# A change to a kernel

A Trainium2 kernel in raw Bass. Each change is traced through the code before it is run; then its result is given, and at the end why.

## The inputs

From the reference program:

~~~python
kernel_name = 'mk_xattn_seq_d4_seqx_r8_687a22'
~~~

The reference program's inputs, by name, type and shape:

~~~text
x: float32 [4, 256, 256]
ctx_2048: float32 [4, 64, 256]
mask_BxS2_ik0: int32 [4, 64]
mask_BxS2_bf1: bool [4, 64]
L0_xattn_q_w: float32 [256, 256]
L0_xattn_q_b: float32 [256]
L0_xattn_kv_w: float32 [256, 512]
L0_xattn_kv_b: float32 [512]
L0_xattn_out_w: float32 [256, 256]
L0_xattn_out_b: float32 [256]
L0_xattn_postnorm_w: float32 [256]
L0_xattn_mlp_w1: float32 [256, 1024]
L0_xattn_mlp_b1: float32 [1024]
L0_xattn_mlp_w2: float32 [1024, 256]
L0_xattn_mlp_b2: float32 [256]
L1_xattn_ln1_scale: float32 [256]
L1_xattn_ln1_offset: float32 [256]
L1_xattn_wq1: float32 [256, 2048]
L1_xattn_bq1: float32 [2048]
L1_xattn_wk1: float32 [256, 2048]
L1_xattn_bk1: float32 [2048]
L1_xattn_wv1: float32 [256, 2048]
L1_xattn_bv1: float32 [2048]
L1_xattn_wo1: float32 [2048, 256]
L1_xattn_bo1: float32 [256]
L1_xattn_bias_k1: float32 [1, 1, 16, 128]
L1_xattn_bias_v1: float32 [1, 1, 16, 128]
L1_xattn_ln2_scale: float32 [256]
L1_xattn_ln2_offset: float32 [256]
L1_xattn_wq2: float32 [256, 2048]
L1_xattn_bq2: float32 [2048]
L1_xattn_wk2: float32 [256, 2048]
L1_xattn_bk2: float32 [2048]
L1_xattn_wv2: float32 [256, 2048]
L1_xattn_bv2: float32 [2048]
L1_xattn_wo2: float32 [2048, 256]
L1_xattn_bo2: float32 [256]
L1_xattn_bias_k2: float32 [1, 1, 16, 128]
L1_xattn_bias_v2: float32 [1, 1, 16, 128]
L1_xattn_ln_mlp_scale: float32 [256]
L1_xattn_ln_mlp_offset: float32 [256]
L1_xattn_w_fc1: float32 [256, 1024]
L1_xattn_b_fc1: float32 [1024]
L1_xattn_w_fc2: float32 [1024, 256]
L1_xattn_b_fc2: float32 [256]
L2_xattn_ln1_w: float32 [256]
L2_xattn_ln1_b: float32 [256]
L2_xattn_q_w: float32 [256, 256]
L2_xattn_q_b: float32 [256]
L2_xattn_k_w: float32 [256, 256]
L2_xattn_k_b: float32 [256]
L2_xattn_v_w: float32 [256, 256]
L2_xattn_v_b: float32 [256]
L2_xattn_cproj_w: float32 [256, 256]
L2_xattn_cproj_b: float32 [256]
L2_xattn_ln2_w: float32 [256]
L2_xattn_ln2_b: float32 [256]
L2_xattn_fc_w: float32 [256, 1024]
L2_xattn_fc_b: float32 [1024]
L2_xattn_proj_w: float32 [1024, 256]
L2_xattn_proj_b: float32 [256]
L3_xattn_ln1_scale: float32 [256]
L3_xattn_ln1_offset: float32 [256]
L3_xattn_wq1: float32 [256, 2048]
L3_xattn_bq1: float32 [2048]
L3_xattn_wk1: float32 [256, 2048]
L3_xattn_bk1: float32 [2048]
L3_xattn_wv1: float32 [256, 2048]
L3_xattn_bv1: float32 [2048]
L3_xattn_wo1: float32 [2048, 256]
L3_xattn_bo1: float32 [256]
L3_xattn_bias_k1: float32 [1, 1, 16, 128]
L3_xattn_bias_v1: float32 [1, 1, 16, 128]
L3_xattn_ln2_scale: float32 [256]
L3_xattn_ln2_offset: float32 [256]
L3_xattn_wq2: float32 [256, 2048]
L3_xattn_bq2: float32 [2048]
L3_xattn_wk2: float32 [256, 2048]
L3_xattn_bk2: float32 [2048]
L3_xattn_wv2: float32 [256, 2048]
L3_xattn_bv2: float32 [2048]
L3_xattn_wo2: float32 [2048, 256]
L3_xattn_bo2: float32 [256]
L3_xattn_bias_k2: float32 [1, 1, 16, 128]
L3_xattn_bias_v2: float32 [1, 1, 16, 128]
L3_xattn_ln_mlp_scale: float32 [256]
L3_xattn_ln_mlp_offset: float32 [256]
L3_xattn_w_fc1: float32 [256, 1024]
L3_xattn_b_fc1: float32 [1024]
L3_xattn_w_fc2: float32 [1024, 256]
L3_xattn_b_fc2: float32 [256]
~~~

## The kernel

This version passes the check below. Parts that the changes do not touch are left out, as marked.

~~~python
import numpy as np
from contextlib import ExitStack
import concourse.bass as bass
from concourse import mybir
F32 = mybir.dt.float32
F32R = mybir.dt.float32r
I32 = mybir.dt.int32
U8 = mybir.dt.uint8
ACT = mybir.ActivationFunctionType
ALU = mybir.AluOpType
AX = mybir.AxisListType
P = 128
D = 256
DH = D // P
B = 4
S = 256
C = 64
TOK = B * S
TILES = TOK // P
H = 16
PAIRS = H // 2
HD = 16
HK = 128
F = 1024
FT = F // P
# ... lines 26 to 28 left out
WIDTH = 4 * D
RING = 3
# ... lines 31 to 34 left out
for _l, _i in ATTN:
# ... lines 36 to 38 left out
    _col(f"{_l}_ln{_i}_scale", DH)
    _col(f"{_l}_ln{_i}_offset", DH)
for _l in ("L1", "L3"):
    _col(f"{_l}_ln_mlp_scale", DH)
    _col(f"{_l}_ln_mlp_offset", DH)
    _col(f"{_l}_b_fc1", FT)
# ... lines 45 to 51 left out
_col("L0_mlp_b1", FT)
# ... lines 53 to 59 left out
_col("L2_fc_b", FT)
# ... lines 61 to 63 left out
UPDATES = [("L0", TILES), ("M0", B), ("T0", TILES), ("T1", TILES), ("M1", B),
           ("L2", TILES), ("M2", B), ("T2", TILES), ("T3", TILES), ("M3", B)]
def rows_before(phase):
    n = 0
    for name, k in UPDATES:
        if name == phase:
            return n
        n += k
    return n
def norms_before(phase):
    n = 0
    for name, k in UPDATES[1:]:
        if name == phase:
            return n
        n += k
    return n
def build(nc, t):
    ctx = ExitStack()
    with ctx:
# ... lines 83 to 87 left out
        x0 = sb("x0", [P, TILES, D])
        ctxT = sb("ctxT", [P, 2, DH, B * C])
        cols = sb("cols", [P, NCOLS])
        brow = sb("brow", [P, len(ROWS), D])
        ident = sb("ident", [P, P])
# ... lines 93 to 124 left out
        ring = sb("ring", [P, RING, WIDTH])
        wp2 = ring[:, 0:2, :]
        vw2 = ring[:, 2, :].rearrange("p (w d n) -> p w d n", w=2, d=DH)
        w1 = sb("w1", [P, DH, F])
        w2 = sb("w2", [P, FT, D])
# ... lines 130 to 150 left out
        hid = arena[:, 0:4096].rearrange("p (k f n) -> p k f n", k=2, f=FT)
        ps = ctx.enter_context(nc.psum_tensor("ps", [P, 8, 512], F32))
# ... lines 153 to 159 left out
        in_ring = [sem(f"in_ring{i}") for i in range(RING)]
# ... lines 161 to 181 left out
        kv_ps = sem("kv_ps")
        k_ready = sem("k_ready")
        kb_ready = sem("kb_ready")
        v_ready = sem("v_ready")
# ... lines 186 to 193 left out
        z_ready = sem("z_ready")
        zT_ps = sem("zT_ps")
        h_ready = sem("h_ready")
        s_ps = sem("s_ps")
        s_used = sem("s_used")
# ... lines 199 to 205 left out
        rows_done = sem("rows_done")
# ... lines 207 to 212 left out
        var_ready = sem("var_ready")
        rstd_ready = sem("rstd_ready")
        zm_ready = sem("zm_ready")
        zmT_ps = sem("zmT_ps")
        hm_ready = sem("hm_ready")
        f1_ps = sem("f1_ps")
        hid_ready = sem("hid_ready")
# ... lines 220 to 242 left out
        MLPS = {"M0": ("L0", 0), "M1": ("L1", 1), "M2": ("L2", 2), "M3": ("L3", 3)}
        @block.sync
        def _(sp):
# ... lines 246 to 253 left out
            sp.dma_start(ctxT[:, :, :, :], t["ctxT"]).then_inc(in_w0, 16)
# ... lines 255 to 257 left out
            def load_mlp(l):
                if l > 0:
                    sp.wait_ge(rows_done, rows_before(f"M{l - 1}") + B)
                sp.dma_start(w1[:, :, :], t["w1"][l]).then_inc(in_mlp, 16)
                sp.dma_start(w2[:, :, :], t["w2"][l]).then_inc(in_mlp, 16)
            def load_keys(a):
# ... lines 264 to 266 left out
                for h in range(H):
                    n = a * H + h
                    if n >= RING:
                        sp.wait_ge(head_used, n - RING + 1)
                    sp.dma_start(ring[:, n % RING, :], t["heads"][a, h]).then_inc(in_ring[n % RING], 16)
# ... lines 272 to 279 left out
            sp.wait_ge(rows_done, rows_before("M2"))
# ... lines 281 to 283 left out
            for b in range(B):
                sp.wait_ge(rows_done, rows_before("M3") + b + 1)
# ... lines 286 to 288 left out
        def _(pool):
            g = nc.gpsimd
            g.memset(ident[:, :], 0.0).then_inc(pool_set, 1)
# ... lines 292 to 300 left out
            g.affine_select(out=ident[:, :], in_=ident[:, :], compare_op=ALU.not_equal, fill=1.0,
# ... lines 302 to 322 left out
            def keys(a):
                for h in range(H):
                    n = a * H + h
                    if n >= 2:
                        pool.wait_ge(a_ps, n - 1)
                    else:
                        pool.wait_ge(in_vec, 64)
                    l, i = ATTN[a]
                    g.tensor_copy(KT[:, n % 2, B * C:B * C + 1], col(f"{l}_bias_k{i}", h)).then_inc(kb_ready, 1)
# ... lines 332 to 347 left out
            for n in range(TILES):
                add_row(x0, n, "L0_out_b")
            for n in range(4, 2 * B * PAIRS):
                parts(n)
            def power(phase, i, width):
                n, k = norms_before(phase) + i, i % 2
# ... lines 354 to 362 stand in the diff
                        power(f"T{a}", n + 2, 1)
                    pool.wait_ge(rinv_ready, 8 * a + n + 1)
                    pm = prob[:, k, 0:H * C].rearrange("p (h c) -> p h c", h=H)
                    g.tensor_tensor(pm, pm, rinv[:, k, :].unsqueeze(2).broadcast_to([P, H, C]), ALU.mult)
                    pb = prob[:, k, H * C:H * C + H]
                    g.tensor_tensor(pb, pb, rinv[:, k, :], ALU.mult).then_inc(p_ready, 1)
            def mlp_rows(l, name):
                power(f"M{l}", 0, 2)
                power(f"M{l}", 1, 2)
                for b in range(B):
                    if 1 <= b < B - 1:
                        power(f"M{l}", b + 1, 2)
                    for n in (2 * b, 2 * b + 1):
                        if l > 0:
                            pool.wait_ge(zm_ready, l * B + b + 1)
# ... lines 378 to 385 stand in the diff
            power("L2", 0, 1)
            power("L2", 1, 1)
            for n in range(TILES):
                if n + 2 < TILES:
                    power("L2", n + 2, 1)
# ... lines 391 to 398 stand in the diff
        @block.tensor
        def _(pe):
            mm = nc.tensor.matmul
            def project(lo, hi):
                for n in range(lo, hi):
# ... lines 404 to 407 left out
                    if kind == "kc":
                        for d in range(DH):
                            mm(o[:, 0:B * C], wp2[:, d, 512 + i * P:512 + (i + 1) * P], ctxT[:, 0, d, :],
                               start=(d == 0), stop=False)
                        mm(o[:, 0:B * C], e16q[:, :], mask[:, l, :], start=False, stop=True).then_inc(proj_ps, 1)
                    elif kind == "vc":
                        w = vw0 if l == 0 else vw2[:, 0, :, :]
                        for d in range(DH):
                            m = mm(o[:, 0:D], ctxD[:, d, i, :], w[:, d, :], start=(d == 0), stop=(d == 1))
                        m.then_inc(proj_ps, 1)
                    else:
                        rows = kinT[:, :, i // 2, C + (i % 2) * P:C + (i % 2 + 1) * P]
                        for d in range(DH):
                            m = mm(o[:, 0:D], rows[:, d, :], vw0[:, d, :], start=(d == 0), stop=(d == 1))
                        m.then_inc(proj_ps, 1)
            def attend0():
# ... lines 424 to 427 left out
                def spread(n):
                    pair, w = n // 2, n % 2
                    b, r = pair // PAIRS, pair % PAIRS
                    if n >= 1:
                        pe.wait_ge(kq_copied, n)
                    for d in range(DH):
                        if w == 0:
                            mm(ps[:, 7, 0:KEYS0], ws0[:, d, 1, r, :], kinT[:, d, b, :], start=(d == 0), stop=False)
                        else:
                            last = mm(ps[:, 7, 0:S], ws0[:, d, 0, r, :], kinT[:, d, b, C:KEYS0],
                                      start=(d == 0), stop=(d == 1))
                    if w == 0:
                        last = mm(ps[:, 7, 0:C], e48[:, :], mask[:, 0, b * C:(b + 1) * C], start=False, stop=True)
                    last.then_inc(kq_ps, 1)
                def scores(n):
# ... lines 443 to 446 left out
                    for e in range(2):
# ... lines 448 to 451 left out
                        if e == 0:
                            mm(ps[:, j, 0:S], q, lat, start=True, stop=True)
                            mm(ps[:, j, S:KEYS0], q, kc, start=True, stop=True)
                        else:
                            last = mm(ps[:, j, 0:KEYS0], q, KQ[C * e:C * e + C, pair % 3, 0, :], start=True, stop=True)
                    last.then_inc(s0_ps, 1)
                def turn(n):
# ... lines 459 to 462 left out
                    for c in range(5):
                        last = nc.tensor.transpose(ps[:, 4 + c // 3, (c % 3) * P:(c % 3 + 1) * P],
                                                   prob[:, n % 2, c * P:(c + 1) * P], ident[:, :])
                    last.then_inc(t0_ps, 1)
                def values(n):
# ... lines 468 to 474 left out
                    mm(o, pT[:, k, 2, :], VC[:, b, r, :, :].rearrange("p e c -> p (e c)"), start=True, stop=False)
                    for e in range(2):
                        for v in range(2):
                            last = mm(o[:, e * VO:(e + 1) * VO], pT[:, k, 3 * e + v, :], V0[:, 2 * b + v, 2 * r + e, :],
                                      start=False, stop=(e == 1 and v == 1))
                    last.then_inc(pv0_ps, 1)
                def output_turn(g):
                    pe.wait_ge(pv0_used, 2 * PAIRS * (g // 2 + 1))
                    for d in range(DH):
                        last = nc.tensor.transpose(ps[:, 7, d * P:(d + 1) * P], on0[:, g, d * P:(d + 1) * P], ident[:, :])
                    last.then_inc(oT_ps, 1)
                def output(g):
                    k = g % 2
                    pe.wait_ge(oT_ready, g + 1)
                    for d in range(DH):
                        last = mm(ps[:, 7, 256:512], oT[:, k, d, :], ow0[:, d, :], start=(d == 0), stop=(d == 1))
                    last.then_inc(o_ps, 1)
                for n in range(4):
                    spread(n)
                pe.wait_ge(proj_act, act_jobs(NJ0))
                pe.wait_ge(proj_dve, NJ0 // 2)
                for i in range(N + 3):
                    if i < N:
                        scores(i)
                    if i + 4 < 2 * B * PAIRS:
                        if i >= OUT0 and (i - OUT0) % (2 * PAIRS) in (2, 4):
                            g = 2 * ((i - OUT0) // (2 * PAIRS)) + (i - OUT0) % (2 * PAIRS) // 2 - 1
                            pe.wait_ge(rows_done, g + 1)
# ... lines 503 to 505 left out
                        spread(i + 4)
# ... lines 507 to 510 left out
                    if i >= OUT0 and i < N:
                        step = (i - OUT0) % (2 * PAIRS)
                        g = 2 * ((i - OUT0) // (2 * PAIRS)) + step // 2
                        if step in (0, 2):
                            pe.wait_ge(kq_copied, min(i + 5, 2 * B * PAIRS))
                            output_turn(g)
                        if step in (1, 3):
                            pe.wait_ge(kq_copied, min(i + 5, 2 * B * PAIRS))
                            output(g)
                for g in (TILES - 2, TILES - 1):
# ... lines 521 to 542 stand in the diff
                    pe.wait_ge(k_ready, n + 1)
                    pe.wait_ge(kb_ready, n + 1)
                    if n >= 1:
                        pe.wait_ge(a_ready, n)
                    for d in range(DH):
                        mm(ps[:, 2 + d, 0:B * C + 1], w[:, 512 + d * P:512 + (d + 1) * P], KT[:, k, :], start=True, stop=True)
                    mm(ps[0:2, 4, 0:B * C + 1], col(f"{l}_bq{i}", 2 * h, 2), KT[:, k, :], start=True, stop=True).then_inc(a_ps, 1)
                    pe.wait_ge(v_ready, n + 1)
                    if n >= 2:
                        pe.wait_ge(vw_act, n - 1)
                        pe.wait_ge(vw_dve, n - 1)
                    for g in range(2):
                        last = mm(ps[:, 5 + k, g * D:(g + 1) * D], VT[:, k, g * P:(g + 1) * P], w[:, 768:1024],
                                  start=True, stop=True)
# ... lines 557 to 579 stand in the diff
                pe.wait_ge(a_ready, H * (a + 1))
                pe.wait_ge(ones_ready, 1)
                pe.wait_ge(vw_act, H * (a + 1))
                pe.wait_ge(vw_dve, H * (a + 1))
                def scores(g):
                    n, k, b = base + g, g % 2, g // 2
                    pe.wait_ge(h_ready, n + 1)
# ... lines 587 to 592 stand in the diff
                        for d in range(DH):
                            mm(o, hT[:, k, d, 0:P],
                               A[:, d, b // 2, cols_of, sl, :].rearrange("p r s k -> p r (s k)"),
                               start=(d == 0), stop=False)
                        mm(o, ones_r[:, :], cb[:, b // 2, cols_of, sl, :].rearrange("p r s k -> p r (s k)"),
                           start=False, stop=True)
                    for d in range(DH):
                        mm(ps[:, 2, 0:H], hT[:, k, d, 0:P], Ab[:, d, b % 2, :], start=(d == 0), stop=False)
                    mm(ps[:, 2, 0:H], ones_r[:, :], cbb[:, b % 2, :], start=False, stop=True).then_inc(s_ps, 1)
                def turn_p(g):
                    n, k = base + g, g % 2
                    pe.wait_ge(p_ready, 8 * a + g + 1)
                    if n >= 1:
                        pe.wait_ge(pT_act, n)
                    if 8 * a + g >= 1:
                        pe.wait_ge(pT_dve, 8 * a + g)
                    for c in range(PAIRS):
                        nc.tensor.transpose(ps[:, 3 + c // 4, (c % 4) * P:(c % 4 + 1) * P],
                                            prob[:, k, c * P:(c + 1) * P], ident[:, :])
                    nc.tensor.transpose(ps[0:VO, 5, 0:P], prob[:, k, H * C:PN], ident[:, :]).then_inc(pT_ps, 1)
                def output(g):
                    n, k, b = base + g, g % 2, g // 2
                    pe.wait_ge(pT_act, n + 1)
                    pe.wait_ge(pT_dve, 8 * a + g + 1)
                    if g >= 1:
                        pe.wait_ge(rows_done, rows_before(f"T{a}") + g)
# ... lines 619 to 629 stand in the diff
                    if i >= 1:
                        output(i - 1)
            def attend2(seq):
                base = seq * TILES
                pe.wait_ge(rows_done, rows_before("L2"))
# ... lines 635 to 638 left out
                def queries(g):
                    pe.wait_ge(h_ready, base + g + 1)
                    if g >= 1:
                        pe.wait_ge(q_ready, g)
                    for m in range(4):
                        for d in range(DH):
                            last = mm(ps[:, 4, m * P:(m + 1) * P], wp2[:, d, m * P:(m + 1) * P], hT[:, g % 2, d, 0:P],
                                      start=(d == 0), stop=(d == 1))
                    last.then_inc(q_ps, 1)
                def scores(g):
                    k, b = g % 2, g // 2
                    pe.wait_ge(q_ready, g + 1)
                    for h in range(H):
                        j, m = h % 4, h // 4
                        last = mm(ps[:, j, m * C:(m + 1) * C], qT2[32 * j:32 * j + 32, k, m, :],
                                  KC[32 * j:32 * j + 32, m, b * C:(b + 1) * C], start=True, stop=True)
                    last.then_inc(s_ps, 1)
                def turn_p(g):
                    n, k = base + g, g % 2
                    pe.wait_ge(e_ready, n + 1)
                    pe.wait_ge(pT_act, n)
                    for c in range(PAIRS):
                        last = nc.tensor.transpose(ps[:, 5 + c // 4, (c % 4) * P:(c % 4 + 1) * P],
                                                   prob[:, k, c * P:(c + 1) * P], ident[:, :])
                    last.then_inc(pT_ps, 1)
                def values(g):
                    n, k, b = base + g, g % 2, g // 2
                    pe.wait_ge(pT_act, n + 1)
                    for r in range(PAIRS):
                        at = 256 + r % 4 * 2 * VO
                        last = mm(ps[:, r // 4, at:at + 2 * VO], pT[:, k, r, :],
                                  VC[:, b, r, :, :].rearrange("p e c -> p (e c)"), start=True, stop=True)
                    last.then_inc(pv_ps, 1)
                def output(g):
                    pe.wait_ge(oT_ready, TILES + g + 1)
                    for d in range(DH):
                        last = mm(ps[:, 3, 256:512], oT[:, g % 2, d, :], vw2[:, 1, d, :], start=(d == 0), stop=(d == 1))
                    last.then_inc(o_ps, 1)
                def turns(gz, go):
                    if 1 <= gz <= TILES:
                        pe.wait_ge(h_ready, base + gz)
                    if 1 <= go <= TILES:
                        pe.wait_ge(oT_ready, TILES + go)
                    if 0 <= go < TILES:
                        pe.wait_ge(on_ready, go + 1)
                        for d in range(DH):
                            last = nc.tensor.transpose(ps[:, 7, 256 + d * P:256 + (d + 1) * P],
                                                       on[:, go % 2, d * P:(d + 1) * P], ident[:, :])
                        last.then_inc(oT_ps, 1)
                    if gz < TILES:
                        pe.wait_ge(z_ready, base + gz + 1)
                        for d in range(DH):
                            last = nc.tensor.transpose(ps[:, 7, d * P:(d + 1) * P],
                                                       z[:, gz % 2, 0, d * P:(d + 1) * P], ident[:, :])
                        last.then_inc(zT_ps, 1)
# ... lines 694 to 696 left out
                for i in range(TILES + 3):
                    if 1 <= i <= TILES:
                        pe.wait_ge(s_used, base + i)
                    if i >= 3:
                        pe.wait_ge(on_ready, i - 2)
                    if i >= 4:
                        pe.wait_ge(rows_done, rows_before("L2") + i - 3)
# ... lines 704 to 709 left out
                    if 1 <= i <= TILES:
                        turn_p(i - 1)
                    if i + 1 < TILES:
                        queries(i + 1)
                    if i < TILES + 2:
# ... lines 715 to 721 stand in the diff
                    pe.wait_ge(zm_ready, base + b + 1)
                    if b >= 1:
                        pe.wait_ge(hm_ready, base + b)
                    for d in range(DH):
                        for u in range(2):
                            last = nc.tensor.transpose(ps[:, 4, d * 256 + u * P:d * 256 + (u + 1) * P],
                                                       z[:, k, u, d * P:(d + 1) * P], ident[:, :])
                    last.then_inc(zmT_ps, 1)
                def up(b):
                    k = b % 2
                    pe.wait_ge(hm_ready, base + b + 1)
                    for f in range(FT):
                        if b >= 1 and f % 2 == 0:
                            pe.wait_ge(hid_ready, (base + b - 1) * FT + f + 2)
                        for d in range(DH):
                            last = mm(ps[:, f // 2, (f % 2) * 256:(f % 2 + 1) * 256], w1[:, d, f * P:(f + 1) * P],
                                      hT[:, k, d, :], start=(d == 0), stop=(d == 1))
                        last.then_inc(f1_ps, 1)
                def down(b):
                    k = b % 2
                    pe.wait_ge(hid_ready, (base + b + 1) * FT)
                    if b >= 1:
                        pe.wait_ge(rows_done, rows_before(f"M{l}") + b)
                    for u in range(2):
                        for f in range(FT):
                            last = mm(ps[:, 5 + u, 0:D], hid[:, k, f, u * P:(u + 1) * P], w2[:, f, :],
# ... lines 748 to 756 stand in the diff
                        down(i - 1)
            pe.wait_ge(in_act, 16 * 3)
            pe.wait_ge(consts_ready, 1)
            pe.wait_ge(mask_ready, 1)
# ... lines 761 to 776 stand in the diff
            kind, l, i, j = JOBS[n]
            o = ps[:, n % 7, :]
            pre = "L0" if l == 0 else "L2"
            if kind == "kc":
# ... lines 781 to 787 left out
        def _(act):
# ... lines 789 to 841 left out
            def scaled(n, scale, offset):
                k = n % 2
                act.wait_ge(zT_ps, n + 1)
                for d in range(DH):
                    last = a_(hT[:, k, d, 0:P], ps[:, 7, d * P:(d + 1) * P], ACT.Identity,
                              scale=col(scale, d), bias=col(offset, d))
                last.then_inc(h_ready, 1)
            def mlp(l, scale, offset, bias, gelu):
                base = l * B
                def turned(b):
                    k = b % 2
                    act.wait_ge(zmT_ps, base + b + 1)
# ... lines 854 to 858 left out
                for b in range(B):
                    if b >= 2:
                        act.wait_ge(f2_ps, base + b - 1)
                    for f in range(FT):
                        if f % 2 == 0:
                            act.wait_ge(f1_ps, (base + b) * FT + f + 2)
                        a_(hid[:, b % 2, f, :], ps[:, f // 2, (f % 2) * 256:(f % 2 + 1) * 256], gelu,
# ... lines 866 to 874 stand in the diff
                    if step < H:
                        act.wait_ge(kv_ps, n + 1)
                        if n >= 2:
                            act.wait_ge(a_ps, n - 1)
                        a_(KT[:, k, 0:B * C], ps[:, k, 0:B * C], ACT.Identity, bias=col(f"{l}_bk{i}", step))\
                            .then_inc(k_ready, 1)
                        if n >= 2:
# ... lines 882 to 887 stand in the diff
                        a_(VW[C:P, 1 - h % 2:B:2, h // 2, :], ps[C:P, 5 + n % 2, :].rearrange("p (g n) -> p g n", g=2),
                           ACT.Copy).then_inc(vw_act, 1)
# ... lines 890 to 896 stand in the diff
                        act.wait_ge(pT_ps, n + 1)
                        a_(pT[:, k, 0:4, :], ps[:, 3, :].rearrange("p (c n) -> p c n", c=4), ACT.Copy).then_inc(pT_act, 1)
                    if g + 1 < TILES:
                        scaled(base + g + 1, f"{l}_ln{i}_scale", f"{l}_ln{i}_offset")
                    if g < TILES:
                        n, k = base + g, g % 2
                        act.wait_ge(s_used, n + 1)
                        a_(prob[:, k, 0:H * C + H], prob[:, k, 0:H * C + H], ACT.Exp, scale=float(HK) ** -0.5)\
                            .then_inc(e_ready, 1)
            def attend2(seq):
                base = seq * TILES
# ... lines 908 to 910 left out
                scaled(base, "L2_ln1_w", "L2_ln1_b")
                scaled(base + 1, "L2_ln1_w", "L2_ln1_b")
                for i in range(TILES + 2):
                    if 1 <= i <= TILES:
                        n, k = base + i - 1, (i - 1) % 2
                        act.wait_ge(pT_ps, n + 1)
                        for half in range(2):
                            last = a_(pT[:, k, 4 * half:4 * half + 4, :],
                                      ps[:, 5 + half, :].rearrange("p (c n) -> p c n", c=4), ACT.Copy)
                        last.then_inc(pT_act, 1)
                    if i < TILES:
                        n, k = base + i, i % 2
                        act.wait_ge(s_used, n + 1)
                        a_(prob[:, k, 0:H * C], prob[:, k, 0:H * C], ACT.Exp, scale=float(HD) ** -0.5)\
                            .then_inc(e_ready, 1)
                    if i >= 2:
                        if i + 2 < TILES:
                            act.wait_ge(zT_ps, base + i + 3)
                        turned_o(TILES + i - 2, "L2_v_b", 256)
# ... lines 930 to 945 stand in the diff
        def _(dve):
            v = nc.vector
            steps = [0]
# ... lines 949 to 988 left out
            def rows0(g):
                dve.wait_ge(o_ps, g + 1)
                dve.wait_ge(xb_ready, g + 1)
                v.tensor_tensor(x0[:, g, :], ps[:, 7, 256:512], x0[:, g, :], ALU.add).then_inc(rows_done, 1)
            N = TILES * PAIRS
            for i in range(N + 4):
                if i < N:
                    max0(i)
                if i >= 4:
                    normal0(i - 4)
                if 2 <= i < N + 2:
# ... lines 1000 to 1007 stand in the diff
                else:
                    link(v.bn_stats(stat[:, k, u, :], src))
                    link(v.bn_aggr(mv[:, k, u, :], stat[:, k, u, :]))
                return v.tensor_scalar(var[:, k, u:u + 1], mv[:, k, u, 1:2], 1e-6 if rms else 1e-5, None, ALU.add)
            def normalise(dst, src, k, u, rms):
# ... lines 1013 to 1044 stand in the diff
                    dve.wait_ge(a_ps, n + 1)
                    slots = slice(0, 4, 3) if par == 0 else slice(1, 3)
                    for d in range(DH):
                        v.tensor_copy(A[:, d, :, h // 2, slots, :],
                                      ps[:, 2 + d, 0:B * C].rearrange("p (g s k) -> p g s k", g=2, s=2))
                    link(v.tensor_scalar(cb_round[:, :], ps[0:2, 4, 0:B * C + 1], cols[0:2, CBP + 1:CBP + 2], None,
                                         ALU.mult))
                    def parts(dst, lo, hi, fold):
                        return v.scalar_tensor_tensor(dst, fold(ps[0:2, 4, lo:hi]), cols[0:2, CBP:CBP + 1],
                                                      fold(cb_round[:, lo:hi].bitcast(F32)), ALU.mult, ALU.add)
                    for g in range(2):
                        parts(cb[:, g, h // 2, slots, :], 2 * g * C, 2 * (g + 1) * C,
                              lambda ap: ap.rearrange("p (s k) -> p s k", s=2))
                    for e in range(2):
                        at = h ^ e
                        v.tensor_copy(Ab[:, :, e, at:at + 1], ps[:, 2:4, B * C:B * C + 1])
                        last = parts(cbb[:, e, at:at + 1], B * C, B * C + 1, lambda ap: ap)
                    last.then_inc(a_ready, 1)
                    dve.wait_ge(vw_ps, n + 1)
                    v.tensor_copy(VW[0:C, par:B:2, h // 2, :], ps[0:C, 5 + k, :].rearrange("p (g n) -> p g n", g=2))\
                        .then_inc(vw_dve, 1)
                dve.wait_ge(vwb_ps, 2 * a + 1)
                v.tensor_copy(VWb[:, 0, :], ps[0:VO, 7, 0:D]).then_inc(vwb_ready, 1)
                dve.wait_ge(vwb_ps, 2 * a + 2)
                v.tensor_copy(VWb[:, 1, :], ps[0:VO, 0, 0:D]).then_inc(vwb_ready, 1)
            def tile_spread(g):
                spread(x[:, g, :], g % 2, 0, False).then_inc(var_ready, 1)
            def tile_z(phase, n, g):
                k = g % 2
                if n >= 2:
                    dve.wait_ge(zT_ps, n - 1)
                dve.wait_ge(rstd_ready, norms_before(phase) + g + 1)
# ... lines 1077 to 1096 stand in the diff
                        main = ps[:, 0:2, :].rearrange("p q (h c) -> p (q h) c", c=C)
                        pm = prob[:, k, 0:H * C].rearrange("p (h c) -> p h c", h=H)
                        pb = prob[:, k, H * C:H * C + H]
                        link(v.tensor_reduce(mx[:, k, :], main, AX.X, ALU.max))
                        link(v.tensor_tensor(mx2[:, k, :], mx[:, k, :], ps[:, 2, 0:H], ALU.max))
                        v.tensor_tensor(pm, main, mx2[:, k, :].unsqueeze(2).broadcast_to([P, H, C]), ALU.subtract)
                        v.tensor_tensor(pb, ps[:, 2, 0:H], mx2[:, k, :], ALU.subtract).then_inc(s_used, 1)
                        dve.wait_ge(e_ready, n + 1)
                        link(v.tensor_reduce(sm[:, k, :], pm, AX.X, ALU.add))
                        link(v.tensor_tensor(sm[:, k, :], sm[:, k, :], pb, ALU.add))
                        v.reciprocal(rinv[:, k, :], sm[:, k, :]).then_inc(rinv_ready, 1)
                    if g >= 1:
                        dve.wait_ge(o_ps, TILES + base + g)
                        v.tensor_tensor(x[:, g - 1, :], ps[:, 6, 0:D], x[:, g - 1, :], ALU.add).then_inc(rows_done, 1)
            def attend2(seq):
                base = seq * TILES
                dve.wait_ge(rows_done, rows_before("L2"))
# ... lines 1114 to 1121 left out
                def values(g):
                    k = g % 2
                    dve.wait_ge(pv_ps, g + 1)
                    o = ps[:, 0:2, 256:256 + PAIRS * VO].rearrange("p q (h c) -> p q h c", h=PAIRS)
                    rk = rinv[:, k, :].rearrange("p (q h) -> p q h", q=2)
# ... lines 1127 to 1138 stand in the diff
                        dve.wait_ge(s_ps, base + i + 1)
                    if 2 <= i < TILES + 2:
                        values(i - 2)
                    if i < TILES:
                        k = i % 2
                        main = ps[:, 0:4, 0:4 * C].rearrange("p j (m c) -> p j m c", c=C)
                        mj = mx[:, k, :].rearrange("p (j m) -> p j m", j=4)
                        pm = prob[:, k, 0:H * C].rearrange("p (m j c) -> p j m c", m=4, j=4)
# ... lines 1147 to 1152 stand in the diff
                        dve.wait_ge(xb_ready, TILES * XB_AT["L2"] + g + 1)
                        v.tensor_tensor(x[:, g, :], ps[:, 3, 256:512], x[:, g, :], ALU.add).then_inc(rows_done, 1)
                    if i + 1 < TILES:
                        queries(i + 1)
                    if i + 4 < TILES:
                        tile_spread(i + 4)
# ... lines 1159 to 1175 stand in the diff
    return np.ascontiguousarray(np.asarray(w).reshape(-1, P, w.shape[-1]).transpose(1, 0, 2))
def _padded(w):
    out = np.zeros((w.shape[0], H, 32), w.dtype)
    out[:, :, :HD] = w.reshape(w.shape[0], H, HD)
# ... lines 1180 to 1184 left out
def _spread_bias(v, row48):
# ... lines 1186 to 1188 left out
    return out.reshape(PAIRS, P).T
# ... lines 1190 to 1192 left out
def _padded_bias(v, row16):
# ... lines 1194 to 1196 left out
    return out.reshape(4, P).T
def _layout(i):
# ... lines 1199 to 1203 left out
    kinT = _halves(np.ascontiguousarray(kin.reshape(B * KEYS0, D).T)).reshape(P, DH, B, KEYS0)
    cT = np.ascontiguousarray(i["ctx_2048"].reshape(B * C, D).T)
# ... lines 1206 to 1208 left out
    for name, (at, n) in COLS.items():
# ... lines 1210 to 1214 left out
        elif name == "q_parts":
            v = _parts("HHLH")
        elif name == "k_parts":
            v = _parts("HLHH")
        elif "_bq" in name:
            v = np.repeat(i[name].reshape(H, P), 2, axis=0).T
        elif name == "L0_k_b":
            v = _spread_bias(kvb[:, 0], 0.0)
        elif name == "L0_q_b":
            v = _spread_bias(i[name], 1.0)
        elif name == "L0_v_b":
            v = kvb[:, 1].reshape(n, P).T
        elif name == "L2_q_b":
            v = _padded_bias(i[name], 1.0)
        elif name == "L2_k_b":
            v = _padded_bias(i[name], 0.0)
        else:
            v = i[name].reshape(n, P).T
# ... lines 1233 to 1236 left out
    for a, (l, k) in enumerate(ATTN):
        wk = i[f"{l}_wk{k}"].reshape(DH, P, H, HK).transpose(2, 1, 0, 3).reshape(H, P, D)
        wv = i[f"{l}_wv{k}"].reshape(DH, P, H, HK).transpose(2, 1, 0, 3).reshape(H, P, D)
        wqT = i[f"{l}_wq{k}"].T.reshape(H, HK, D)
# ... lines 1241 to 1245 left out
    return {
        "ctxT": np.stack([_halves(cT), _halves(cTs)], axis=1),
# ... lines 1248 to 1281 left out
~~~

## The check

Each version is built for the chip and then run in the instruction-level simulator with its race detector on. The run must end, and the outputs must be finite and agree with the reference within bounds. A version can fail by a data race, a semaphore race, a deadlock, NaN or inf, wrong values, a read of memory that it has not written, or a refusal by the build. The simulator fills memory that was never written with NaN and refuses most reads of bytes that still belong to an earlier tile.

## Change 1, to the kernel above

~~~diff
--- before.py
+++ after.py
@@ -354,9 +354,10 @@
                 pool.wait_ge(var_ready, n + 1)
                 g.tensor_tensor(rstd[:, k, 0:width], var[:, k, 0:width], neg_half[:, 0:width], ALU.pow)\
                     .then_inc(rstd_ready, 1)
-            def tokens(a):
+            def first_norms(a):
                 power(f"T{a}", 0, 1)
                 power(f"T{a}", 1, 1)
+            def tokens(a):
                 for n in range(TILES):
                     k = n % 2
                     if n + 2 < TILES:
@@ -378,8 +379,10 @@
                         add_row(x, n, name)
             pool.wait_ge(xb_ready, TILES)
             mlp_rows(0, "L0_mlp_b2")
+            first_norms(0)
             keys(0)
             tokens(0)
+            first_norms(1)
             keys(1)
             tokens(1)
             mlp_rows(1, "L1_b_fc2")
@@ -391,8 +394,10 @@
                 pool.wait_ge(z_ready, 2 * TILES + n + 1)
                 add_row(x, n, "L2_cproj_b")
             mlp_rows(2, "L2_proj_b")
+            first_norms(2)
             keys(2)
             tokens(2)
+            first_norms(3)
             keys(3)
             tokens(3)
             mlp_rows(3, "L3_b_fc2")
@@ -521,22 +526,29 @@
                     pe.wait_ge(rows_done, g)
                     output_turn(g)
                     output(g)
-            def keys(a):
+            def heads_kv(a, h):
+                n = a * H + h
+                k, w = n % 2, ring[:, n % RING, :]
+                pe.wait_ge(in_ring[n % RING], 16 * (n // RING + 1))
+                if h >= 2:
+                    pe.wait_ge(k_ready, n - 1)
+                    pe.wait_ge(v_ready, n - 1)
+                for d in range(DH):
+                    mm(ps[:, k, 0:B * C], w[:, d * P:(d + 1) * P], ctxT[:, 0, d, :], start=(d == 0), stop=(d == 1))
+                for d in range(DH):
+                    last = mm(ps[:, k, 256:512], w[:, 256 + d * P:256 + (d + 1) * P], ctxT[:, h % 2, d, :],
+                              start=(d == 0), stop=(d == 1))
+                last.then_inc(kv_ps, 1)
+            def turn_z(tile, n):
+                k = tile % 2
+                pe.wait_ge(z_ready, n + 1)
+                if n >= 1:
+                    pe.wait_ge(h_ready, n)
+                for d in range(DH):
+                    last = nc.tensor.transpose(ps[:, 7, d * P:(d + 1) * P], z[:, k, 0, d * P:(d + 1) * P], ident[:, :])
+                last.then_inc(zT_ps, 1)
+            def keys(a, seq):
                 l, i = ATTN[a]
-                pe.wait_ge(rows_done, rows_before(f"T{a}"))
-                def heads_kv(h):
-                    n = a * H + h
-                    k, w = n % 2, ring[:, n % RING, :]
-                    pe.wait_ge(in_ring[n % RING], 16 * (n // RING + 1))
-                    if h >= 2:
-                        pe.wait_ge(k_ready, n - 1)
-                        pe.wait_ge(v_ready, n - 1)
-                    for d in range(DH):
-                        mm(ps[:, k, 0:B * C], w[:, d * P:(d + 1) * P], ctxT[:, 0, d, :], start=(d == 0), stop=(d == 1))
-                    for d in range(DH):
-                        last = mm(ps[:, k, 256:512], w[:, 256 + d * P:256 + (d + 1) * P], ctxT[:, h % 2, d, :],
-                                  start=(d == 0), stop=(d == 1))
-                    last.then_inc(kv_ps, 1)
                 def products(h):
                     n = a * H + h
                     k, w = n % 2, ring[:, n % RING, :]
@@ -557,23 +569,17 @@
                     last.then_inc(vw_ps, 1)
                     if h == 0:
                         pe.wait_ge(in_bv, 16 * (a + 1))
+                        pe.wait_ge(h_ready, seq * TILES + 1)
                     mm(ps[0:VO, 7, 0:D], bvz[:, h, :], w[:, 768:1024], start=(h == 0), stop=False).then_inc(head_used, 1)
-                for step in range(H + 1):
-                    if step < H:
-                        heads_kv(step)
-                    if step >= 1:
-                        products(step - 1)
+                turn_z(0, seq * TILES)
+                pe.wait_ge(rows_done, rows_before(f"T{a}"))
+                for h in range(H):
+                    if h >= 1 and h + 1 < H:
+                        heads_kv(a, h + 1)
+                    products(h)
                 mm(ps[0:VO, 7, 0:D], e16[:, :], bo[:, a, :], start=False, stop=True).then_inc(vwb_ps, 1)
                 pe.wait_ge(vwb_ready, 2 * a + 1)
                 mm(ps[0:VO, 0, 0:D], perm[:, :], VWb[:, 0, :], start=True, stop=True).then_inc(vwb_ps, 1)
-            def turn_z(tile, n):
-                k = tile % 2
-                pe.wait_ge(z_ready, n + 1)
-                if n >= 1:
-                    pe.wait_ge(h_ready, n)
-                for d in range(DH):
-                    last = nc.tensor.transpose(ps[:, 7, d * P:(d + 1) * P], z[:, k, 0, d * P:(d + 1) * P], ident[:, :])
-                last.then_inc(zT_ps, 1)
             def tokens(a, seq):
                 base = seq * TILES
                 pe.wait_ge(vwb_ready, 2 * a + 2)
@@ -587,6 +593,8 @@
                     if g >= 1:
                         pe.wait_ge(s_used, n)
                     for half in range(2):
+                        if half == 1 and g >= 1:
+                            turn_p(g - 1)
                         o = ps[:, half, :]
                         cols_of = slice(4 * half, 4 * half + 4)
                         sl = slice(2 * (b % 2), 2 * (b % 2) + 2)
@@ -619,11 +627,14 @@
                     for c in range(PAIRS):
                         mm(ps[:, 6, 0:D], pT[:, k, c, :], VW[:, b, c, :], start=(c == 0), stop=False)
                     mm(ps[:, 6, 0:D], pT[0:VO, k, 8, :], VWb[:, b % 2, :], start=False, stop=True).then_inc(o_ps, 1)
-                turn_z(0, base)
                 for i in range(TILES + 1):
                     if i < TILES:
                         scores(i)
-                    if i >= 1:
+                    else:
+                        if a % 2 == 0:
+                            pe.wait_ge(s_used, base + TILES)
+                            heads_kv(a + 1, 0)
+                            heads_kv(a + 1, 1)
                         turn_p(i - 1)
                     if i + 1 < TILES:
                         turn_z(i + 1, base + i + 1)
@@ -715,7 +726,6 @@
                         turns(i + 2, i - 2)
             def mlp(l):
                 base = l * B
-                pe.wait_ge(rows_done, rows_before(f"M{l}"))
                 pe.wait_ge(in_mlp, 32 * (l + 1))
                 def turn(b):
                     k = b % 2
@@ -748,9 +758,14 @@
                                       start=(f == 0), stop=(f == FT - 1))
                     last.then_inc(f2_ps, 1)
                 turn(0)
+                pe.wait_ge(rows_done, rows_before(f"M{l}"))
                 for i in range(B + 1):
                     if i < B:
                         up(i)
+                    elif l % 2 == 0:
+                        pe.wait_ge(hid_ready, (base + B - 1) * FT + 4)
+                        heads_kv(l, 0)
+                        heads_kv(l, 1)
                     if i + 1 < B:
                         turn(i + 1)
                     if i >= 1:
@@ -761,16 +776,16 @@
             project(0, NJ0)
             attend0()
             mlp(0)
-            keys(0)
+            keys(0, 0)
             tokens(0, 0)
-            keys(1)
+            keys(1, 1)
             tokens(1, 1)
             mlp(1)
             attend2(2)
             mlp(2)
-            keys(2)
+            keys(2, 3)
             tokens(2, 3)
-            keys(3)
+            keys(3, 4)
             tokens(3, 4)
             mlp(3)
         def job_out(eng, copy, n):
@@ -866,9 +881,8 @@
                            bias=col(bias, f)).then_inc(hid_ready, 1)
                     if b + 1 < B:
                         turned(b + 1)
-            def keys(a):
+            def keys(a, seq):
                 l, i = ATTN[a]
-                act.wait_ge(rows_done, rows_before(f"T{a}"))
                 for step in range(H + 1):
                     n = a * H + step
                     k = n % 2
@@ -882,6 +896,8 @@
                             act.wait_ge(vw_ps, n - 1)
                         a_(VT[:, k, :], ps[:, k, 256:512], ACT.Identity, bias=col(f"{l}_bv{i}", step))\
                             .then_inc(v_ready, 1)
+                    if step == 1:
+                        scaled(seq * TILES, f"{l}_ln{i}_scale", f"{l}_ln{i}_offset")
                     if step >= 1:
                         n, h = n - 1, step - 1
                         act.wait_ge(vw_ps, n + 1)
@@ -890,7 +906,6 @@
             def tokens(a, seq):
                 base = seq * TILES
                 l, i = ATTN[a]
-                scaled(base, f"{l}_ln{i}_scale", f"{l}_ln{i}_offset")
                 for g in range(TILES + 1):
                     if g >= 1:
                         n, k = base + g - 1, (g - 1) % 2
@@ -930,16 +945,16 @@
                     if i + 2 < TILES:
                         scaled(base + i + 2, "L2_ln1_w", "L2_ln1_b")
             mlp(0, "L0_postnorm_w", "zero", "L0_mlp_b1", ACT.Gelu_apprx_tanh)
-            keys(0)
+            keys(0, 0)
             tokens(0, 0)
-            keys(1)
+            keys(1, 1)
             tokens(1, 1)
             mlp(1, "L1_ln_mlp_scale", "L1_ln_mlp_offset", "L1_b_fc1", ACT.Gelu)
             attend2(2)
             mlp(2, "L2_ln2_w", "L2_ln2_b", "L2_fc_b", ACT.Gelu_apprx_tanh)
-            keys(2)
+            keys(2, 3)
             tokens(2, 3)
-            keys(3)
+            keys(3, 4)
             tokens(3, 4)
             mlp(3, "L3_ln_mlp_scale", "L3_ln_mlp_offset", "L3_b_fc1", ACT.Gelu)
         @block.vector
@@ -1000,8 +1015,6 @@
                     copy0(i - 2)
                 if OUT0 <= i < N and (i - OUT0) % (2 * PAIRS) in (1, 3):
                     rows0(2 * ((i - OUT0) // (2 * PAIRS)) + (i - OUT0) % (2 * PAIRS) // 2)
-            rows0(TILES - 2)
-            rows0(TILES - 1)
             def spread(src, k, u, rms):
                 if rms:
                     link(v.tensor_tensor_reduce(sq[:, :], src, src, 1.0 / D, 0.0, ALU.mult, ALU.add, mv[:, k, u, 1:2]))
@@ -1013,32 +1026,49 @@
                 if rms:
                     return v.tensor_scalar(dst, src, rstd[:, k, u:u + 1], None, ALU.mult)
                 return v.tensor_scalar(dst, src, mv[:, k, u, 0:1], rstd[:, k, u:u + 1], ALU.subtract, ALU.mult)
+            def mlp_spread(l, b):
+                src, rms = (x0, True) if l == 0 else (x, False)
+                for u in range(2):
+                    last = spread(src[:, 2 * b + u, :], b % 2, u, rms)
+                last.then_inc(var_ready, 1)
+            def mlp_z(l, b):
+                src, rms = (x0, True) if l == 0 else (x, False)
+                k = b % 2
+                if b >= 2:
+                    dve.wait_ge(zmT_ps, l * B + b - 1)
+                dve.wait_ge(rstd_ready, norms_before(f"M{l}") + b + 1)
+                for u in range(2):
+                    last = normalise(z[:, k, u, :], src[:, 2 * b + u, :], k, u, rms)
+                last.then_inc(zm_ready, 1)
             def mlp(l):
                 base = l * B
-                src, rms = (x0, True) if l == 0 else (x, False)
-                def norm(b):
-                    k = b % 2
-                    for u in range(2):
-                        last = spread(src[:, 2 * b + u, :], k, u, rms)
-                    last.then_inc(var_ready, 1)
-                    if b >= 2:
-                        dve.wait_ge(zmT_ps, base + b - 1)
-                    dve.wait_ge(rstd_ready, norms_before(f"M{l}") + b + 1)
-                    for u in range(2):
-                        last = normalise(z[:, k, u, :], src[:, 2 * b + u, :], k, u, rms)
-                    last.then_inc(zm_ready, 1)
                 dve.wait_ge(rows_done, rows_before(f"M{l}"))
-                norm(0)
-                norm(1)
+                mlp_spread(l, 1)
+                mlp_z(l, 1)
                 for b in range(B):
                     if b + 2 < B:
-                        norm(b + 2)
+                        mlp_spread(l, b + 2)
+                        mlp_z(l, b + 2)
+                    if l == 1 and b == B - 1:
+                        dve.wait_ge(zmT_ps, base + B)
+                        dve.wait_ge(rows_done, rows_before("M1") + B // 2 + 1)
+                        first_z2()
                     dve.wait_ge(f2_ps, base + b + 1)
                     dve.wait_ge(xb_ready, TILES * XB_AT[f"M{l}"] + 2 * b + 2)
                     v.tensor_tensor(x[:, 2 * b:2 * b + 2, :], ps[:, 5:7, 0:D], x[:, 2 * b:2 * b + 2, :], ALU.add)\
                         .then_inc(rows_done, 1)
+            def first_z2():
+                tile_spread(0)
+                tile_spread(1)
+                for g in range(2):
+                    tile_z("L2", 2 * TILES + g, g)
+                    tile_spread(g + 2)
             CBP = COLS["cb_parts"][0]
-            def keys(a):
+            def keys(a, seq):
+                dve.wait_ge(rows_done, rows_before(f"T{a}"))
+                tile_spread(0)
+                tile_spread(1)
+                tile_z(f"T{a}", seq * TILES, 0)
                 for h in range(H):
                     n = a * H + h
                     k, par = n % 2, h % 2
@@ -1077,20 +1107,21 @@
                 normalise(z[:, k, 0, :], x[:, g, :], k, 0, False).then_inc(z_ready, 1)
             def tokens(a, seq):
                 base = seq * TILES
-                dve.wait_ge(rows_done, rows_before(f"T{a}"))
-                tile_spread(0)
-                tile_spread(1)
-                tile_z(f"T{a}", base, 0)
                 for g in range(TILES + 1):
                     if g + 2 < TILES:
                         tile_spread(g + 2)
                     if g + 1 < TILES:
                         tile_z(f"T{a}", base + g + 1, g + 1)
+                    if g == TILES and a % 2 == 1:
+                        dve.wait_ge(rows_done, rows_before(f"T{a}") + 2)
+                        mlp_spread(a, 0)
                     if g >= 1:
                         n, k = base + g - 1, (g - 1) % 2
                         dve.wait_ge(pT_ps, n + 1)
                         v.tensor_copy(pT[:, k, 4:8, :], ps[:, 4, :].rearrange("p (c n) -> p c n", c=4))
                         v.tensor_copy(pT[0:VO, k, 8, :], ps[0:VO, 5, 0:P]).then_inc(pT_dve, 1)
+                    if g == TILES and a % 2 == 1:
+                        mlp_z(a, 0)
                     if g < TILES:
                         n, k = base + g, g % 2
                         dve.wait_ge(s_ps, n + 1)
@@ -1127,12 +1158,7 @@
                     link(v.reciprocal(rk, o[:, :, :, HD]))
                     v.tensor_tensor(on[:, k, :].rearrange("p (q h c) -> p q h c", q=2, h=PAIRS), o[:, :, :, 0:HD],
                                     rk.unsqueeze(3).broadcast_to([P, 2, PAIRS, HD]), ALU.mult).then_inc(on_ready, 1)
-                tile_spread(0)
-                tile_spread(1)
-                for g in range(3):
-                    tile_z("L2", base + g, g)
-                    if g < 2:
-                        tile_spread(g + 2)
+                tile_z("L2", base + 2, 2)
                 queries(0)
                 for i in range(TILES + 3):
                     if i < TILES:
@@ -1147,6 +1173,11 @@
                         link(v.tensor_reduce(mj, main, AX.X, ALU.max))
                         v.tensor_tensor(pm, main, mj.unsqueeze(3).broadcast_to([P, 4, 4, C]), ALU.subtract)\
                             .then_inc(s_used, 1)
+                    if i == TILES:
+                        dve.wait_ge(rows_done, rows_before("L2") + 2)
+                        mlp_spread(2, 0)
+                    if i == TILES + 1:
+                        mlp_z(2, 0)
                     if i >= 3:
                         g = i - 3
                         dve.wait_ge(o_ps, TILES + base + g + 1)
@@ -1159,17 +1190,22 @@
                     if i + 3 < TILES:
                         tile_z("L2", base + i + 3, i + 3)
             XB_AT = {"M0": 1, "M1": 2, "L2": 3, "M2": 4, "M3": 5}
+            dve.wait_ge(rows_done, 2)
+            mlp_spread(0, 0)
+            rows0(TILES - 2)
+            mlp_z(0, 0)
+            rows0(TILES - 1)
             mlp(0)
-            keys(0)
+            keys(0, 0)
             tokens(0, 0)
-            keys(1)
+            keys(1, 1)
             tokens(1, 1)
             mlp(1)
             attend2(2)
             mlp(2)
-            keys(2)
+            keys(2, 3)
             tokens(2, 3)
-            keys(3)
+            keys(3, 4)
             tokens(3, 4)
             mlp(3)
 def _halves(w):
~~~

### Trace

1. The hunks, in the diff's order.
- Pool: `tokens` loses its first two `power` calls to `first_norms(a)`, called before `keys(a)` (`var_ready`, `rstd_ready`).
- PE: `heads_kv` and `turn_z` are hoisted. `keys` starts with `turn_z(0, ...)` (bank 7), then waits for the rows, then runs products. It adds an `h_ready` wait before the bank 7 matmul at h = 0.
- PE tokens: `turn_p(g - 1)` (banks 3, 4, 5) sits between the halves of `scores(g)`. Heads 0 and 1 of the next set (banks 0, 1) run at the end for even `a`.
- PE mlp: the row wait moves behind `turn(0)` (bank 4). Heads 0 and 1 run at i = 4 for even `l`.
- ACT: `keys` loses its row wait and takes in the first `scaled`.
- DVE: norms are split into `mlp_spread` and `mlp_z`. Block 0 is done early, `first_z2` runs in `mlp(1)`, and the first tile norms move to `keys`.

2. Do Pool and DVE still agree on norm order? DVE raises `var_ready` as M0 0..3, T0 0..7, T1 0..7, M1 0..3, L2, M2 and so on, since each early `mlp_spread(l, 0)` comes after the last spread of the phase before. Pool runs `power` in the same order. With `first_norms(1)`, DVE enters `keys(1)` with `tile_spread(0)`, `tile_spread(1)`, then `tile_z`. Pool leaves tokens(0) after n = 7, whose `rinv_ready` comes from DVE trip 7, so it reaches `first_norms(1)` and then `keys(1)`. No cycle appears.

3. Head schedule in PE. Heads 0, 1 of a = 0 and 2 come from mlp(0) and mlp(2), and those of a = 1 and 3 from tokens(0) and tokens(2). In `keys`, h = 0 runs products(0), h = 1 runs head 2 and products(1), h = 14 runs head 15, and h = 15 runs products only. All 16 heads occur once, in the old order. For a = 0, head 2 waits `k_ready` and `v_ready` at 1, which is head 0 drained from bank 0.

4. Could early heads overwrite live banks? In mlp(0), `up(3)` fills banks 0..3 by `f // 2`. The wait is `(base + B - 1) * FT + 4` = 28, so f = 0..3 of block 3 have been read by ACT and banks 0, 1 are free. `down(3)` then writes banks 5, 6 only. In tokens(0), `s_used` at base + 8 = 8 follows both DVE subtracts of tile 7, which read banks 0 to 2; the later `turn_p(7)` and `output(7)` use banks 3 to 6. Between there and ACT's `kv_ps` wait only banks 7 and 4 to 6 are touched. Closed.

5. Does ACT `keys` without the row wait write KT or VT too soon? For n = 16 it waits `a_ps` 15 and `vw_ps` 15, so head 14's use of slot 0 is over. VW is written only after `vw_ps`, and PE issues products after `rows_done`. Whether VT shares bytes with `hid` is in left-out lines. Pool's old `keys(0)` could already write KT's bias column during mlp(0), so at least that column was never guarded by that wait.

6. Deadlock in the start of `keys`? PE `turn_z` waits `z_ready`. DVE gives it after the row wait and `rstd_ready` from `first_norms`. ACT does steps 0 and 1 from heads already issued, then `scaled` from `zT_ps`. PE products(0) needs `k_ready`, `kb_ready`, `v_ready`, then `h_ready` seq * 8 + 1. ACT issues `scaled` before its wait on `vw_ps` of head 0, so the `h_ready` wait is met. That wait also clears bank 7 before the `bvz` matmul. The hT slot 0 write follows `zT_ps`, behind all earlier PE reads of hT.

7. `turn_p` inside `scores`: at g = 1 PE has written bank 0 and waits `p_ready` 8a + 1. That needs the exp of tile 0 (ACT trip 0, after `scaled(1)`, whose transpose PE issued at i = 0), `rinv` of tile 0 and Pool n = 0, whose `power(2)` uses the spread at DVE trip 0. None depends on `s_ps` of tile 1. At a middle g = 4, `pT_act` base + 3 and `pT_dve` 8a + 3 come from trip 3, already finishing. At i = 8 the else branch runs `turn_p(7)`. Each tile is turned once, and DVE meets `pT_ps` before its `s_ps` wait. Half 0's group is in bank 0 and closed or complete before the transposes, which go elsewhere.

8. Early MLP block 0 after tokens(1). At g = 8 DVE has added rows 0..6, so `rows_done` T1 + 2 is met. The `pT_ps` wait on tile 7 precedes `mlp_z(1, 0)`, and PE put `turn_z(6)` and `turn_z(7)` before that, so z slot 0 is free. Pool reaches `power("M1", 0)` after `rinv_ready` of tile 7, given at trip 7. PE `turn(0)` overwrites bank 4 after `zm_ready`, which follows DVE's bank 4 copy. Pool's bias rows 0, 1 are disjoint from row 7.

9. Block 0 of M0: `rows_done` 2, spread, `rows0(6)`, `mlp_z`, `rows0(7)`. PE `output_turn(7)` waits `rows_done` 7, given by `rows0(6)`; Pool's `power` needs its parts, `xb_ready` and the `var_ready` that the spread gives. PE `turn(0)` comes after output(7) in program order, and bank 4's pT readers ended before output(6). Whether z, sq or stat overlaps attend0's storage is left out.

10. M2 block 0: at i = 8 rows 0..4 are done, and z slot 0's tile 6 was transposed at i = 4, before later `s_ps` waits. At i = 9 Pool has left its L2 loop, since all `z_ready` are given by i = 4. Bank 4's queries are drained by `q_ready`.

11. `first_z2` at b = 3: `zmT_ps` 8 frees z, and `rows_done` M1 + 3 covers rows 0..5 where 0..3 are read. tile_z n = 16, 17 wait `zT_ps` 15, 16, both reached. Pool has `zm_ready` 8 and goes on to L2 power. PE `down(3)` needs `rows_done` M1 + 3, already given. Order is spread 0, 1, z 0, spread 2, z 1, spread 3; attend2 then does z 2 and spread 4 at i = 0. Same slot sequence as before, with n = 18 waiting `zT_ps` 17 from PE's first turns. Pool's early bias on rows 0, 1 runs ahead of no pending read; `xb_ready` only exceeds the waited 24.

12. Loading of the ring: heads taken inside mlp(0) and mlp(2) need SP to have loaded them before those phases end. `load_keys` shows only `head_used`, long met; its lines 264 to 266 and the call order are left out.

13. Weighing: no printed line yields a cycle or an unordered pair. The riskiest access is the early head write of banks 0, 1 during the last MLP block, closed by `pe.wait_ge(hid_ready, (base + B - 1) * FT + 4)`. What remains is hidden aliasing and the loading order. A pass is forecast.

Verdict before the run: it passes the check (chance of passing: 80 in 100).

### Result

The version passed the check.

## Why change 1 passed

A near version deadlocked:

~~~text
DeadlockException: Deadlock detected!
simulate(): machine quiescent with 29 timeline(s) still parked — deadlock:
  core 0 I-137: parked on SemWait { wait: SyncWait { sync_type: semaphore, id: 155, ant_name: Some("rows_done"), wait_mode: sem_ge_imm, wait_value: Some(32), wait_reg: None }, receive_overhead_ns: 0 }
  core 0 I-4314: parked on SemWait { wait: SyncWait { sync_type: semaphore, id: 155, ant_name: Some("rows_done"), wait_mode: sem_ge_imm, wait_value: Some(32), wait_reg: None }, receive_overhead_ns: 12 }
[cut]
~~~

From that version to this one:

~~~diff
--- before.py
+++ after.py
@@ -1061,8 +1061,7 @@
                 tile_spread(0)
                 tile_spread(1)
-                for g in range(3):
+                for g in range(2):
                     tile_z("L2", 2 * TILES + g, g)
-                    if g < 2:
-                        tile_spread(g + 2)
+                    tile_spread(g + 2)
             CBP = COLS["cb_parts"][0]
             def keys(a, seq):
@@ -1160,4 +1159,5 @@
                     v.tensor_tensor(on[:, k, :].rearrange("p (q h c) -> p q h c", q=2, h=PAIRS), o[:, :, :, 0:HD],
                                     rk.unsqueeze(3).broadcast_to([P, 2, PAIRS, HD]), ALU.mult).then_inc(on_ready, 1)
+                tile_z("L2", base + 2, 2)
                 queries(0)
                 for i in range(TILES + 3):
~~~

The place where it could most easily have broken is the early start of the L2 norms inside `mlp(1)`. `first_z2()` runs at b = 3, before DVE's last M1 add, and that add raises `rows_done` to 8 + 4 + 8 + 8 + 4 = 32.

`tile_z` waits `zT_ps` at n - 1. T0 and T1 give 16 transposes before L2, so n = 16 and 17 need 15 and 16, already reached. The bound `for g in range(2)` keeps it right, and `tile_z("L2", base + 2, 2)` now stands in `attend2`, behind DVE's own wait on `rows_done`.

The near version looped over `range(3)`. Its n = 18 waited for `zT_ps` 17. That transpose is PE's first in `attend2`, behind `pe.wait_ge(rows_done, rows_before("L2"))`, which is 32. DVE could not reach the add that gives 32, so the two engines waited on each other.

The message shows I-137 and I-4314 parked on `rows_done` at 32. The PE wait is likely one of them; DVE's own park lies in the cut part. The rule comes from the code: an engine's wait must not need an increment that stands behind it in its own program. On a chip the near version would hang by the same waits, not run.

The trace in hindsight. The forecast was right. Step 11 decided it: it recounted n = 16 and 17 against `zT_ps` 15 and 16, and placed n = 18, which needs 17, after PE's first turns in `attend2`. No step's conclusion is found false, but the last but one sentence of step 4 is wrong in its list: `turn_p(7)` also writes bank 3 after the early heads, as the step itself says one sentence earlier; banks 0 and 1 stay untouched, so the step's result holds. Step 5 (whether VT shares bytes with `hid`), step 9 (storage of z, sq and stat in attend0, and when bank 4's readers end) and step 12 (ring loading order) rested on left-out lines. The pass settles these doubts for the simulator only.

To carry over. When a norm or another producer is moved ahead of an engine's last increment of a phase, count each wait it brings along and check that the engine giving that count is not itself waiting for that last increment.
